# Q, K and V projections of the later pairs moved to split float32r matmuls, with alternating context buffers and a reordered pair schedule

A Trainium2 kernel in raw Bass, reviewed for correctness before it was run.

## The reference

~~~python
import numpy as np
import jax
import jax.numpy as jnp
def _softmax(x, axis=-1):
    return jax.nn.softmax(x, axis=axis)
def _gelu(x):
    return jax.nn.gelu(x, approximate=True)
def _silu(x):
    return jax.nn.silu(x)
def _sigmoid(x):
    return jax.nn.sigmoid(x)
def _layernorm(x, axis=-1, eps=1e-05):
    m = jnp.mean(x, axis=axis, keepdims=True)
    v = jnp.var(x, axis=axis, keepdims=True)
    return (x - m) / jnp.sqrt(v + eps)
def _scatter_add(tgt, idx, src, axis=0):
    return tgt.at[idx].add(src)
def _segment_sum(src, seg, n):
    return jax.ops.segment_sum(src, seg, n)
kernel_name = 'mk_flamingo_gated_d1_seqx_r4_573a83'
def setup_inputs(seed: int=0):
    np.random.seed(seed)
    _w = jnp.asarray
    def _rec_inputs():
        import jax
        import jax.numpy as jnp
        _rk = jax.random.key(seed)
        x = -0.0002928 + 1 * jax.random.normal(jax.random.fold_in(_rk, 1), (16, 128, 256), jnp.float32)
        _lenS = 128 - jax.random.randint(jax.random.fold_in(_rk, 7), (16,), 0, max(1, 128 // 4) + 1, jnp.int32)
        _lenS2 = 128 - jax.random.randint(jax.random.fold_in(_rk, 8), (16,), 0, max(1, 128 // 4) + 1, jnp.int32)
        _ctx_1024P = jax.random.normal(jax.random.fold_in(_rk, 11), (16, 16, 256), jnp.float32)
        _ctx_1024c = jax.random.dirichlet(jax.random.fold_in(_rk, 511), 0.3 * jnp.ones((16,), jnp.float32), (16, 128))
        _ctx_1024t = jnp.einsum('bsk,bkd->bsd', _ctx_1024c, _ctx_1024P)
        _ctx_1024t = _ctx_1024t * jax.lax.rsqrt(jnp.mean(jnp.square(_ctx_1024t)) + 1e-12) * 0.953939
        ctx_1024 = -1.39393e-06 + 0.999914 * (_ctx_1024t + 0.3 * jax.random.normal(jax.random.fold_in(_rk, 611), (16, 128, 256), jnp.float32))
        _g = jax.random.normal(jax.random.fold_in(_rk, 9001), (2, 1), jnp.float32)
        _g = jnp.sign(_g) * jnp.maximum(jnp.abs(_g), 1.0) + (_g == 0) * 1.0
        g_xattn = _g[0]
        g_ffn = _g[1]
        return (x, ctx_1024, g_xattn, g_ffn)
    x, ctx_1024, g_xattn, g_ffn = _rec_inputs()
    def _L0_xattn_setup():
        import jax, jax.numpy as jnp
        import numpy as np
        D_MODEL = 256
        NHEAD = 16
        D_HEAD = D_MODEL // NHEAD
        B, L = (2, 512)
        key = jax.random.key(seed)
        ks = jax.random.split(key, 11)
        s = 1.0 / np.sqrt(D_MODEL)
        return {'Q': jax.random.normal(ks[0], (B, L, D_MODEL), jnp.float32), 'K': jax.random.normal(ks[1], (B, L, D_MODEL), jnp.float32), 'V': jax.random.normal(ks[2], (B, L, D_MODEL), jnp.float32), 'Wq': jax.random.normal(ks[3], (D_MODEL, D_MODEL), jnp.float32) * s, 'bq': jax.random.normal(ks[4], (D_MODEL,), jnp.float32) * 0.01, 'Wk': jax.random.normal(ks[5], (D_MODEL, D_MODEL), jnp.float32) * s, 'bk': jax.random.normal(ks[6], (D_MODEL,), jnp.float32) * 0.01, 'Wv': jax.random.normal(ks[7], (D_MODEL, D_MODEL), jnp.float32) * s, 'bv': jax.random.normal(ks[8], (D_MODEL,), jnp.float32) * 0.01, 'Wo': jax.random.normal(ks[9], (D_MODEL, D_MODEL), jnp.float32) * s, 'bo': jax.random.normal(ks[10], (D_MODEL,), jnp.float32) * 0.01}
    _L0_xattn_all = _L0_xattn_setup()
    _L0_xattn_in = {k: v for k, v in _L0_xattn_all.items() if k in ('Wq', 'bq', 'Wk', 'bk', 'Wv', 'bv', 'Wo', 'bo')}
    del _L0_xattn_all
    def _L0_ffn_setup():
        import jax, jax.numpy as jnp
        import numpy as np
        B, T, D = (2, 256, 256)
        E = 16
        H = 512
        K = 2
        HS = H * 2
        key = jax.random.key(seed)
        ks = jax.random.split(key, 16)
        s = 0.02
        f32 = jnp.float32
        return {'x': jax.random.normal(ks[0], (B, T, D), f32), 'Wg': jax.random.normal(ks[1], (D, E), f32) * s, 'W1': jax.random.normal(ks[2], (E, D, H), f32) * s, 'b1': jax.random.normal(ks[3], (E, H), f32) * s, 'W11': jax.random.normal(ks[4], (E, D, H), f32) * s, 'b11': jax.random.normal(ks[5], (E, H), f32) * s, 'W2': jax.random.normal(ks[6], (E, H, D), f32) * s, 'b2': jax.random.normal(ks[7], (E, D), f32) * s, 'Ws1': jax.random.normal(ks[8], (D, HS), f32) * s, 'bs1': jax.random.normal(ks[9], (HS,), f32) * s, 'Ws11': jax.random.normal(ks[10], (D, HS), f32) * s, 'bs11': jax.random.normal(ks[11], (HS,), f32) * s, 'Ws2': jax.random.normal(ks[12], (HS, D), f32) * s, 'bs2': jax.random.normal(ks[13], (D,), f32) * s}
    _L0_ffn_all = _L0_ffn_setup()
    _L0_ffn_in = {k: v for k, v in _L0_ffn_all.items() if k in ('Wg', 'W1', 'b1', 'W11', 'b11', 'W2', 'b2', 'Ws1', 'bs1', 'Ws11', 'bs11', 'Ws2', 'bs2')}
    del _L0_ffn_all
    return {'x': x, 'ctx_1024': ctx_1024, 'g_xattn': g_xattn, 'g_ffn': g_ffn, 'L0_xattn_Wq': _L0_xattn_in['Wq'], 'L0_xattn_bq': _L0_xattn_in['bq'], 'L0_xattn_Wk': _L0_xattn_in['Wk'], 'L0_xattn_bk': _L0_xattn_in['bk'], 'L0_xattn_Wv': _L0_xattn_in['Wv'], 'L0_xattn_bv': _L0_xattn_in['bv'], 'L0_xattn_Wo': _L0_xattn_in['Wo'], 'L0_xattn_bo': _L0_xattn_in['bo'], 'L0_ffn_Wg': _L0_ffn_in['Wg'], 'L0_ffn_W1': _L0_ffn_in['W1'], 'L0_ffn_b1': _L0_ffn_in['b1'], 'L0_ffn_W11': _L0_ffn_in['W11'], 'L0_ffn_b11': _L0_ffn_in['b11'], 'L0_ffn_W2': _L0_ffn_in['W2'], 'L0_ffn_b2': _L0_ffn_in['b2'], 'L0_ffn_Ws1': _L0_ffn_in['Ws1'], 'L0_ffn_bs1': _L0_ffn_in['bs1'], 'L0_ffn_Ws11': _L0_ffn_in['Ws11'], 'L0_ffn_bs11': _L0_ffn_in['bs11'], 'L0_ffn_Ws2': _L0_ffn_in['Ws2'], 'L0_ffn_bs2': _L0_ffn_in['bs2']}
def reference(x, ctx_1024, g_xattn, g_ffn, L0_xattn_Wq, L0_xattn_bq, L0_xattn_Wk, L0_xattn_bk, L0_xattn_Wv, L0_xattn_bv, L0_xattn_Wo, L0_xattn_bo, L0_ffn_Wg, L0_ffn_W1, L0_ffn_b1, L0_ffn_W11, L0_ffn_b11, L0_ffn_W2, L0_ffn_b2, L0_ffn_Ws1, L0_ffn_bs1, L0_ffn_Ws11, L0_ffn_bs11, L0_ffn_Ws2, L0_ffn_bs2):
    import jax
    import jax.numpy as jnp
    def _L0_xattn_ref(Q, K, V, Wq, bq, Wk, bk, Wv, bv, Wo, bo):
        import jax, jax.numpy as jnp
        import numpy as np
        D_MODEL = 256
        NHEAD = 16
        D_HEAD = D_MODEL // NHEAD
        B, L = (2, 512)
        b, l, _ = Q.shape
        q = (Q @ Wq.T + bq).reshape(b, l, NHEAD, D_HEAD)
        k = (K @ Wk.T + bk).reshape(b, l, NHEAD, D_HEAD)
        v = (V @ Wv.T + bv).reshape(b, l, NHEAD, D_HEAD)
        scale = jnp.asarray(1.0 / np.sqrt(D_HEAD), q.dtype)
        scores = jnp.einsum('bqhd,bkhd->bhqk', q, k) * scale
        attn = jax.nn.softmax(scores, axis=-1)
        out = jnp.einsum('bhqk,bkhd->bqhd', attn, v)
        out = out.reshape(b, l, D_MODEL)
        return out @ Wo.T + bo
    def _L0_ffn_ref(x, Wg, W1, b1, W11, b11, W2, b2, Ws1, bs1, Ws11, bs11, Ws2, bs2):
        import jax, jax.numpy as jnp
        import numpy as np
        B, T, D = (2, 256, 256)
        E = 16
        H = 512
        K = 2
        HS = H * 2
        b, t, d = x.shape
        xf = x.reshape(b * t, d)
        n = xf.shape[0]
        logits = xf @ Wg
        _, topi = jax.lax.top_k(logits, K)
        mask = jnp.zeros((n, E), bool).at[jnp.arange(n)[:, None], topi].set(True)
        gates = jax.nn.softmax(jnp.where(mask, logits, -jnp.inf), axis=-1)
        y = jnp.zeros_like(xf)
        for e in range(E):
            h = jax.nn.silu(xf @ W1[e] + b1[e]) * (xf @ W11[e] + b11[e])
            y = y + (h @ W2[e] + b2[e]) * gates[:, e, None]
        z = jax.nn.silu(xf @ Ws1 + bs1) * (xf @ Ws11 + bs11) @ Ws2 + bs2
        return (y + z).reshape(b, t, d)
    x = x + jnp.tanh(g_xattn[0]) * _L0_xattn_ref(_layernorm(x, axis=-1), ctx_1024, ctx_1024, L0_xattn_Wq, L0_xattn_bq, L0_xattn_Wk, L0_xattn_bk, L0_xattn_Wv, L0_xattn_bv, L0_xattn_Wo, L0_xattn_bo)
    x = x + jnp.tanh(g_ffn[0]) * _L0_ffn_ref(_layernorm(x, axis=-1), L0_ffn_Wg, L0_ffn_W1, L0_ffn_b1, L0_ffn_W11, L0_ffn_b11, L0_ffn_W2, L0_ffn_b2, L0_ffn_Ws1, L0_ffn_bs1, L0_ffn_Ws11, L0_ffn_bs11, L0_ffn_Ws2, L0_ffn_bs2)
    return x
_drawn_inputs = setup_inputs
def setup_inputs(seed=0):
    import zlib
    import numpy as np
    out = dict(_drawn_inputs(seed))
    spreads = {}
    factors = {'L0_xattn_bq': 8.0,
     'L0_xattn_bk': 64.0,
     'L0_xattn_bv': 8.0,
     'L0_xattn_bo': 7.651,
     'L0_ffn_Wg': 3.183,
     'L0_ffn_W1': 3.88,
     'L0_ffn_b1': 8.0,
     'L0_ffn_W11': 3.843,
     'L0_ffn_b11': 8.0,
     'L0_ffn_W2': 3.826,
     'L0_ffn_b2': 4.583,
     'L0_ffn_bs1': 39.689,
     'L0_ffn_bs11': 39.864,
     'L0_ffn_bs2': 3.114}
    for name, (base, spread) in spreads.items():
        noise = np.random.default_rng([zlib.crc32(name.encode()), seed]).standard_normal(out[name].shape)
        drawn = base * np.exp(spread * noise) if base else spread * noise
        out[name] = jnp.asarray(drawn.astype(out[name].dtype))
    for name, factor in factors.items():
        out[name] = (out[name] * factor).astype(out[name].dtype)
    return out
~~~

## The kernel before

This version passed the check below.

Parts that the change does not touch are left out, as marked.

~~~python
from contextlib import ExitStack
import concourse.bass as bass
from concourse import mybir
P = 128
F32 = mybir.dt.float32
F32R = mybir.dt.float32r
I32 = mybir.dt.int32
U32 = mybir.dt.uint32
ALU = mybir.AluOpType
ACT = mybir.ActivationFunctionType
AX = mybir.AxisListType
TILES = 16
D = 256
DC = D // P
CTX = 128
NH = 16
DH = D // NH
HG = P // DH
RT = 2
RH = HG // RT
CW = 2 * DH
E = 16
HID = 512
HC = HID // P
SHID = 1024
SC = SHID // P
HALVES = SHID // HID
EPS = 1e-5
SCALE = DH ** -0.5
PAIRS = TILES // 2
UNITS = 4
TOKENS = TILES * P
TOPK = 2
BLOCKS = (TOPK * TOKENS + E * (P - 1)) // P
ROWS = BLOCKS * P
XBUFS = 4
AHEAD = 6
LOOPED = (BLOCKS - 1 - AHEAD) // 4 * 4
ITEMS = E + 2
USLOTS = 2
WSLOTS = 3
UCOLS = 2 * DC * HID
DCOLS = HC * D
BCOLS = 2 * HID + D
ZROWS = WSLOTS * DCOLS // D
ZDMAS = -(-BLOCKS // ZROWS)
GROUP = 4
PIECES = 2 * (PAIRS - 4)
GATHERS = 8
NEXT_PIECES = 4
PAD = TILES // 2
EARLY = 2 * (PAIRS - 1)
WARM = 10
C_ID, C_TRI, C_ONE, C_HM = 0, P, 2 * P, 3 * P
C_IE = C_HM + HG
C_IB = C_IE + E
C_IT = C_IB + BLOCKS
CONSTS = C_IT + TILES
B_Q, B_K, B_V, B_S1, B_S11 = 0, DC, 2 * DC, 3 * DC, 3 * DC + SC
BIASES = 3 * DC + 2 * SC
def flamingo_layer(nc, x, ctx_t, attn_w, col_bias, bo, g_xattn, g_ffn, w_gate, up_w, down_w, expert_bias,
                   bs2, consts, out):
    es = ExitStack()
    with es:
        def sb(name, shape, dt=F32):
            return es.enter_context(nc.sbuf_tensor(name, shape, dt))
        def sem(name):
            return es.enter_context(nc.semaphore(name))
        sorted_x = nc.dram_tensor("sorted_x", (ROWS, D), F32, kind="Internal").ap()
        sorted_y = nc.dram_tensor("sorted_y", (ROWS, D), F32, kind="Internal").ap()
        big = es.enter_context(nc.psum_tensor("big", [P, 2, 2, 512], F32))
        mid = es.enter_context(nc.psum_tensor("mid", [P, 2, 512], F32))
        work = es.enter_context(nc.psum_tensor("work", [P, 512], F32))
        last = es.enter_context(nc.psum_tensor("last", [P, 512], F32))
# ... lines 75 to 108 left out
        ARENA = 16128
# ... lines 110 to 134 left out
        taken[0] -= (4 * TILES + BLOCKS) * E
        blocks_at = taken[0]
        hb1 = part(2 * HID).rearrange("p (s n) -> p s n", s=2)
        hb11 = part(2 * HID).rearrange("p (s n) -> p s n", s=2)
        gg = part(2 * HID).rearrange("p (s n) -> p s n", s=2)
        gT = part(2 * HID).rearrange("p (s c n) -> p s c n", s=2, c=HC)
        xs = part(XBUFS * D).rearrange("p (s n) -> p s n", s=XBUFS)
        ysb = part(2 * D).rearrange("p (s n) -> p s n", s=2)
        raw = part(2 * UCOLS).rearrange("p (s n) -> p s n", s=2)
        gs_hi = u_hi[:, 0, 0:2 * 512].rearrange("p (s n) -> p s n", s=2)
        gs_lo = u_lo[:, 0, 0:2 * 512].rearrange("p (s n) -> p s n", s=2)
        d_hi, d_lo = u_hi[:, 0, 2 * 512:UCOLS], u_lo[:, 0, 2 * 512:UCOLS]
        zeros = oh[:, 0:PAD, :].rearrange("p t e -> p (t e)")
        last_bank = (last, work, mid[:, 0, :], mid[:, 1, :])
        raw_first = dring[:, 1:WSLOTS, :].rearrange("p s n -> p (s n)")
        yg_a = xf_all[:, :, :].rearrange("p (t k) n -> p t k n", k=TOPK)
        yg_b = arena[:, blocks_at:blocks_at + GATHERS * TOPK * D].rearrange("p (t k n) -> p t k n", t=GATHERS, k=TOPK)
        xfs = sb("xfs", [P, 2, D])
        xfT = sb("xfT", [P, DC, 2 * P])
        wg_pad = sb("wg_pad", [P, DC, P])
        stats = sb("stats", [P, 2, 6])
        mv1 = sb("mv1", [P, 2, 2])
        mv2 = sb("mv2", [P, 2, 2])
        ve1 = sb("ve1", [P, 2])
        ve2 = sb("ve2", [P, 2])
        rs1 = sb("rs1", [P, 2])
        rs2 = sb("rs2", [P, 2])
        nm1 = sb("nm1", [P, 2])
        nm2 = sb("nm2", [P, 2])
        off1 = sb("off1", [P, 2])
        off2 = sb("off2", [P, 2])
        mhalf = sb("mhalf", [P, 1])
        carrier = sb("carrier", [P, 1])
        pool_mark = sb("pool_mark", [P, 1])
        head_mask = sb("head_mask", [P, RH])
        nmax = sb("nmax", [P, 2, HG])
        rsum = sb("rsum", [P, 2, HG])
        rinv = sb("rinv", [P, 2, HG])
        gT_ready = sem("gT_ready")
        kT_ready = sem("kT_ready")
        qT_ready = sem("qT_ready")
        xfT_kept = sem("xfT_kept")
        xfT_ps = sem("xfT_ps")
        xfT_ready = sem("xfT_ready")
        xnT_ps = sem("xnT_ps")
        xnT_ready = sem("xnT_ready")
        xsT_ready = sem("xsT_ready")
        ident_loaded = sem("ident_loaded")
        const_loaded = sem("const_loaded")
        bias_loaded = sem("bias_loaded")
        x_first_loaded = sem("x_first_loaded")
        x_second_loaded = sem("x_second_loaded")
# ... lines 187 to 299 left out
        LAST = PAIRS - 1
        @block.sync
        def _(sp):
            sp.dma_start(x_all[:, 0, :], x[:, 0, :]).then_inc(x_first_loaded, 16)
            sp.dma_start(const[:, C_ID:C_ID + P], consts[:, C_ID:C_ID + P]).then_inc(ident_loaded, 16)
            sp.dma_start(wqkvo[:, 1], attn_w[:, 1]).then_inc(k_w_loaded, 16)
            sp.dma_start(bias[:, :], col_bias).then_inc(bias_loaded, 16)
            sp.dma_start(wqkvo[:, 2], attn_w[:, 2]).then_inc(v_w_loaded, 16)
            sp.dma_start(const[:, C_ID + P:CONSTS], consts[:, C_ID + P:CONSTS]).then_inc(const_loaded, 16)
            sp.dma_start(x_all[:, 2:4, :], x[:, 2:4, :]).then_inc(x_next_loaded, 16)
# ... lines 310 to 315 left out
            def load_raw(i):
                sp.dma_start(raw[:, i % 2, :], up_w[i]).then_inc(raw_odd if i % 2 else raw_even, 16)
            def load_down(i):
                done = w_odd if i % 2 else w_even
                sp.dma_start(dring[:, i % WSLOTS, :], down_w[i]).then_inc(done, 16)
                if 0 < i <= E:
                    sp.dma_start(bring[:, i % WSLOTS, :], expert_bias[i - 1].partition_broadcast(P)).then_inc(done, 16)
            sp.wait_ge(exps_done, 1)
            sp.wait_ge(xs_zero, 1)
            for r in range(0, BLOCKS, ZROWS):
                n = min(ZROWS, BLOCKS - r)
                sp.dma_start(sorted_x[r * P:(r + n) * P, :].rearrange("(p t) n -> p t n", p=P),
                             dring[:, :, :].rearrange("p s (t n) -> p (s t) n", n=D)[:, 0:n, :]).then_inc(zeroed, 16)
            sp.wait_ge(ctx_loaded, 48)
            sp.wait_ge(zeroed, 16 * ZDMAS)
            sp.dma_start(raw_first, up_w[0]).then_inc(raw_first_loaded, 16)
# ... lines 332 to 355 left out
            for i in range(3, ITEMS):
                sp.wait_ge(split_done, i - 1)
                load_raw(i)
                sp.wait_ge(w_odd if i % 2 else w_even, 32 * (i // 2))
                if i == 3:
                    sp.wait_ge(z_ps, TILES)
# ... lines 362 to 370 left out
        def _(pe):
            mm, tr = nc.tensor.matmul, nc.tensor.transpose
            def project_xnT(j, bank=work):
                pe.wait_ge(xn_ready, 2 * j + 2)
                for b in range(2):
                    for c in range(DC):
                        i = tr(bank[:, (2 * c + b) * P:(2 * c + b + 1) * P], xn[:, b, c * P:(c + 1) * P], ident)
                i.then_inc(xnT_ps, 1)
            def project(w, src, done, bank):
                for m in range(DC):
                    for c in range(DC):
                        i = mm(bank[:, m * 2 * P:(m + 1) * 2 * P], wqkvo[:, w, c, m * P:(m + 1) * P], src[:, c, :],
                               start=(c == 0), stop=(c == DC - 1))
                i.then_inc(done, 1)
            def project_k(j):
                pe.wait_ge(ctx_loaded, 16 * j + 16)
                project(1, ctxT_1 if isinstance(j, int) and j == 1 else ctxT, k_ps, work)
            def project_q(j, bank=work):
                pe.wait_ge(xnT_ready, j + 1)
                project(0, xnT, q_ps, bank)
            def project_v(j, bank=work, halves=range(2)):
                src = ctxT_1 if isinstance(j, int) and j == 1 else ctxT
                for b in halves:
                    for c in range(DC):
                        i = mm(bank[:, b * D:(b + 1) * D], src[:, c, b * CTX:(b + 1) * CTX], wqkvo[:, 2, c, :],
                               start=(c == 0), stop=(c == DC - 1))
                if 1 in halves:
                    i.then_inc(v_ps, 1)
            def scores(j, u):
                b, m = divmod(u, 2)
                n = 4 * j + u
                pe.wait_ge(kblk_ready, n + 1)
                if u < DC:
                    pe.wait_ge(qT_ready, DC * j + u + 1)
                if not (isinstance(n, int) and n < 2):
                    pe.wait_ge(exps_done, n - 1)
                for r in range(RT):
                    strip = slice(r * P // RT, (r + 1) * P // RT)
                    i = mm(big[:, u % 2, r, :], qT[strip, m, b * P:(b + 1) * P],
                           kblk[strip, u % 2, :, :].rearrange("p h k -> p (h k)"), start=True, stop=True)
                i.then_inc(scores_ready, 1)
# ... lines 412 to 422 left out
            def weigh_values(j, u, slot):
# ... lines 424 to 433 left out
                i.then_inc(av_ready, 1)
            def project_out(j, b, bank=work):
                pe.wait_ge(heads_copied, 4 * j + 2 * b + 2)
                for m in range(DC):
                    i = mm(bank[:, 0:D], outT[:, 2 * b + m, :], wqkvo[:, 3, m, :], start=(m == 0), stop=(m == DC - 1))
                i.then_inc(o_ps, 1)
            def transpose_xf(j):
                pe.wait_ge(xf_ready, 2 * j + 2)
                for b in range(2):
                    for c in range(DC):
                        i = tr(work[:, (2 * c + b) * P:(2 * c + b + 1) * P], xfs[:, b, c * P:(c + 1) * P], ident)
                i.then_inc(xfT_ps, 1)
            def router(j):
                pe.wait_ge(xfT_ready, j + 1)
                for b in range(2):
                    for c in range(DC):
                        i = mm(work[:, b * P:(b + 1) * P], xfT[:, c, b * P:(b + 1) * P], wg_pad[:, c, :],
                               start=(c == 0), stop=(c == DC - 1))
                i.then_inc(lg_ps, 1)
            def pair(j, slot, ahead, ahead2, behind):
                for u in range(UNITS):
                    if behind and u == 0:
                        pe.wait_ge(lg_taken, j - 1) if not isinstance(j, int) or j > 1 else pe.wait_ge(xnT_ready, j + 2)
                        project_out(j - 1, 0)
                    if u < 2:
                        scores(j, u + 2)
                    elif ahead:
                        scores(j + 1, u - 2)
                    if behind and u == 1:
                        pe.wait_ge(kT_ready, DC * j + 2 * DC) if ahead else pe.wait_ge(o_taken, 2 * j - 1)
                        project_out(j - 1, 1)
                    if not behind and u == 0:
                        pe.wait_ge(v_copied, j + 2)
                        project_xnT(j + 1)
                    if ahead and behind and u == 2:
                        pe.wait_ge(qT_ready, DC * j + 2 * DC)
                        project_v(j + 1)
                    if ahead2 and u == 3:
                        pe.wait_ge(xfT_ready, j) if behind else pe.wait_ge(qT_ready, DC * j + 2 * DC)
                        project_xnT(j + 2)
                    transpose_probs(j, u)
                    if ahead and u == 0:
                        pe.wait_ge(o_taken, 2 * j - 1) if behind else pe.wait_ge(xnT_ready, j + 2)
                        project_k(j + 1)
                    if ahead and u == 1:
                        pe.wait_ge(o_taken, 2 * j) if behind else pe.wait_ge(kT_ready, DC * j + 2 * DC)
                        project_q(j + 1)
                    if behind and u == 2:
                        pe.wait_ge(v_copied, j + 2) if ahead else pe.wait_ge(o_taken, 2 * j)
                        transpose_xf(j - 1)
                    if behind and u == 3:
                        if ahead2:
                            pe.wait_ge(xnT_ready, j + 3)
                        router(j - 1)
                    weigh_values(j, u, slot)
# ... lines 489 to 492 left out
            project_xnT(0, mid[:, 0, :])
            pe.wait_ge(k_w_loaded, 16)
            project_k(0)
            pe.wait_ge(q_w_loaded, 16)
            project_q(0, last)
            pe.wait_ge(v_w_loaded, 16)
            project_v(0, mid[:, 1, :], [0])
            scores(0, 0)
            scores(0, 1)
            project_v(0, mid[:, 1, :], [1])
            pe.wait_ge(kT_ready, DC)
            pe.wait_ge(ctx_loaded, 32)
            project_v(1)
            pe.wait_ge(o_w_loaded, 16)
            pe.wait_ge(const_loaded, 16)
            pe.wait_ge(wg_loaded, 16)
            pair(0, 0, True, True, False)
            pair(1, 1, True, True, True)
            with pe.Fori(1, LAST // 2) as i:
                for q in range(2):
                    pair(2 * i + q, q, True, True, True)
            pair(LAST - 1, 0, True, False, True)
            pair(LAST, 1, False, False, True)
            def shared_up(s, c, halves=range(2)):
                h, g = divmod(s, TILES // GROUP)
                n = HC * s + c
                if n >= 2 and 0 in halves:
                    pe.wait_ge(gsh_ready, n - 1)
                slot = (ITEMS - 1) % USLOTS if h else 0
                x_hi = [xfT_hi[:, k, GROUP * P * g:GROUP * P * (g + 1)] for k in range(DC)]
                x_lo = [xfT_lo[:, k, GROUP * P * g:GROUP * P * (g + 1)] for k in range(DC)]
# ... lines 524 to 559 left out
            pe.wait_ge(onehots_ready, 1)
            mm(mid[:, 1, 0:E], const[:, C_ONE:C_ONE + P], run[:, 0, PAD + TILES - 1, :], start=True, stop=True).then_inc(totals_ps, 1)
            mm(mid[:, 0, 0:E], const[:, C_TRI:C_TRI + P], run[:, 0, PAD + TILES - 1, :], start=True, stop=True).then_inc(rank_ps, 1)
            shared_up(0, 3)
            pe.wait_ge(xfT_kept, 4)
# ... lines 565 to 618 left out
            pe.wait_ge(z_taken, 3 * GROUP)
            def slot(n, q, rows, ahead):
                p = q % 2
                if ahead:
# ... lines 623 to 679 left out
        def _(act):
            act.dma_start(x_all[:, 1, :], x[:, 1, :]).then_inc(x_second_loaded, 16)
            act.dma_start(ctxT, ctx_t[0]).then_inc(ctx_loaded, 16)
            act.dma_start(wqkvo[:, 0], attn_w[:, 0]).then_inc(q_w_loaded, 16)
            act.wait_ge(ctx_loaded, 16)
            act.dma_start(ctxT_1, ctx_t[1]).then_inc(ctx_loaded, 16)
            act.dma_start(wqkvo[:, 3], attn_w[:, 3]).then_inc(o_w_loaded, 16)
            def exps(j, u):
                n = 4 * j + u
# ... lines 689 to 708 left out
            def round_xfT(j):
                act.wait_ge(xfT_ready, j + 1)
                nc.scalar.activation(xfT_hi[:, :, bass.ds(2 * P * j, 2 * P)], xfT[:, :, :], ACT.Copy).then_inc(xfT_hi_kept, 1)
            def norm_xf(j):
                act.wait_ge(ln2_rstd, 2 * j + 2)
                if not (isinstance(j, int) and j < 1):
                    act.wait_ge(xf_kept, 32 * j)
                    act.wait_ge(xfT_ps, j)
                for b in range(2):
                    nc.scalar.activation(xfs[:, b, :], x_all[:, 2 * j + b, :], ACT.Identity, bias=off2[:, b:b + 1],
                                         scale=rs2[:, b:b + 1]).then_inc(xf_ready, 1)
            def norm_xn(j):
                act.wait_ge(ln1_rstd, 2 * j + 2)
                act.wait_ge(xnT_ps, j)
                for b in range(2):
                    nc.scalar.activation(xn[:, b, :], x_all[:, 2 * j + b, :], ACT.Identity, bias=off1[:, b:b + 1],
                                         scale=rs1[:, b:b + 1]).then_inc(xn_ready, 1)
            def load_context(j):
                act.wait_ge(v_ps, j)
                act.dma_start(ctxT, ctx_t[j]).then_inc(ctx_loaded, 16)
            def pair(j, ahead, ahead2, behind, behind2):
                for u in range(UNITS):
                    copy_probs(j, u)
                    if behind2 and u == 0:
                        round_xfT(j - 2)
                    if u < 2:
                        exps(j, u + 2)
                    elif ahead:
                        exps(j + 1, u - 2)
                    copy_heads(j, u)
                    if behind and u == 1:
                        norm_xf(j - 1)
                    if ahead2 and u == 1:
                        norm_xn(j + 2)
                    if u == 2 and ahead2:
                        load_context(j + 2)
            act.wait_ge(bias_loaded, 16)
            exps(0, 0)
            act.wait_ge(gate_in_loaded, 32)
            nc.scalar.activation(tanh_g[:, :], gates_in[:, :], ACT.Tanh).then_inc(tanh_ready, 1)
            exps(0, 1)
            pair(0, True, True, False, False)
            pair(1, True, True, True, False)
            with act.Fori(2, LAST - 1) as j:
                pair(j, True, True, True, True)
            pair(LAST - 1, True, False, True, True)
            pair(LAST, False, False, False, True)
            act.wait_ge(raw_odd, 16)
            for n in range(NEXT_PIECES):
                part = slice(n * UCOLS // NEXT_PIECES, (n + 1) * UCOLS // NEXT_PIECES)
                nc.scalar.activation(u_hi[:, 1, part], raw_first[:, part], ACT.Copy).then_inc(next_hi, 1)
            def shared_silu(s, c):
                n = HC * s + c
                o = B_S1 + HC * (s // (TILES // GROUP)) + c
                act.wait_ge(sh_ps, n + 1)
                if n >= 2:
                    act.wait_ge(gsh_ready, n - 1)
                nc.scalar.activation(sil[:, c % 2, :], big[:, c % 2, 0, :], ACT.Silu, bias=bias[:, o:o + 1]) \
                    .then_inc(silu_ready, 1)
# ... lines 768 to 787 left out
            def store_rows(b, p):
                act.wait_ge(y_ready, b + 1)
                act.dma_start(sorted_y[bass.ds(b * P, P), :], ysb[:, p, :]).then_inc(y_st_odd if p else y_st_even, 16)
            def slot(n, q, rows, store, ahead):
                if rows:
                    load_rows(n + AHEAD, (q + AHEAD) % XBUFS)
# ... lines 794 to 829 left out
        def _(dve):
# ... lines 831 to 837 left out
            def carry():
                v.memset(carrier[:, :], 0.0)
            def norm_var(src, mv, ve, nm, b, done):
                carry()
                link(v.bn_stats(stats[:, b, :], src))
                carry()
                link(v.bn_aggr(mv[:, b, :], stats[:, b, :]))
                if nm is not None:
                    v.tensor_scalar(nm[:, b:b + 1], mv[:, b, 0:1], -1.0, None, ALU.mult)
                v.tensor_scalar(ve[:, b:b + 1], mv[:, b, 1:2], EPS, None, ALU.add).then_inc(done, 1)
            def ln1_stats(j, b):
                if not (isinstance(j, int) and j < 1):
                    dve.wait_ge(ln1_rstd, 2 * j)
                norm_var(x_all[:, 2 * j + b, :], mv1, ve1, None if isinstance(j, int) and j < 2 else nm1, b, ln1_var)
            def ln1_apply(j, b):
# ... lines 853 to 855 left out
                v.tensor_scalar(xn[:, b, :], x_all[:, 2 * j + b, :], mv1[:, b, 0:1], rs1[:, b:b + 1],
                                ALU.subtract, ALU.mult).then_inc(xn_ready, 1)
            def add_attention(j, b, bank=work):
                n = 2 * j + b
                dve.wait_ge(o_ps, n + 1)
# ... lines 861 to 869 left out
            def ln2_apply(j, b):
# ... lines 871 to 874 left out
                v.tensor_scalar(xfs[:, b, :], x_all[:, n, :], mv2[:, b, 0:1], rs2[:, b:b + 1],
                                ALU.subtract, ALU.mult).then_inc(xf_ready, 1)
            def row_max(j, u):
                n = 4 * j + u
# ... lines 879 to 887 left out
            def normalise_upper(j, u):
                dve.wait_ge(rinv_ready, 4 * j + u + 1)
                v.tensor_tensor(probs[:, u % 2, 4:HG, :], probs[:, u % 2, 4:HG, :],
                                rinv[:, u % 2, 4:HG].unsqueeze(2).to_broadcast([P, HG - 4, CTX]), ALU.mult).then_inc(upper_ready, 1)
            def copy_upper(j, u):
                n = 4 * j + u
                dve.wait_ge(av_ready, n)
                dve.wait_ge(pt_ready, 2 * n + 2)
                v.tensor_copy(pT[:, 1, :, :].rearrange("p h q -> p (h q)"), mid[:, 1, :]).then_inc(pt_copied, 1)
            def copy_xnT(j, bank=work):
                dve.wait_ge(xnT_ps, j + 1)
                if not (isinstance(j, int) and j < 1):
                    dve.wait_ge(q_ps, j)
                v.tensor_copy(xnT.rearrange("p c n -> p (c n)"), bank[:, :]).then_inc(xnT_ready, 1)
            def copy_k(j):
                dve.wait_ge(k_ps, j + 1)
                if not (isinstance(j, int) and j < 1):
                    dve.wait_ge(kblk_ready, 4 * j)
                for m in range(DC):
                    v.tensor_scalar(kT[:, m, :], work[:, m * 2 * P:(m + 1) * 2 * P], bias[:, B_K + m:B_K + m + 1], None, ALU.add) \
                        .then_inc(kT_ready, 1)
            def copy_q(j, bank=work):
                dve.wait_ge(q_ps, j + 1)
                if not (isinstance(j, int) and j < 1):
                    dve.wait_ge(scores_ready, 4 * j)
                for m in range(DC):
                    v.tensor_scalar(qT[:, m, :], bank[:, m * 2 * P:(m + 1) * 2 * P], bias[:, B_Q + m:B_Q + m + 1], SCALE,
                                    ALU.add, ALU.mult).then_inc(qT_ready, 1)
            def copy_v(j, slot, bank=work):
                dve.wait_ge(v_ps, j + 1)
                if not (isinstance(j, int) and j < 2):
                    dve.wait_ge(av_ready, 4 * j - 4)
                v.tensor_copy(vpad[:, slot, :, :, :].rearrange("p u (s a) (b c) -> p (u s) (a b) c", a=2, b=2)[:, :, 0::3, :],
                              bank[:, :].rearrange("p (s a c) -> p s a c", a=2, c=DH)).then_inc(v_copied, 1)
            def copy_xfT(j):
                dve.wait_ge(xfT_ps, j + 1)
                if not (isinstance(j, int) and j < 1):
                    dve.wait_ge(lg_ps, j)
                    dve.wait_ge(xfT_kept, j)
                v.tensor_copy(xfT[:, :, :].rearrange("p c n -> p (c n)"), work[:, :]).then_inc(xfT_ready, 1)
            def choose_copy(j):
                dve.wait_ge(lg_ps, j + 1)
                v.tensor_copy(logits[:, :, :], work[:, 0:2 * P].rearrange("p (b e) -> p b e", b=2)[:, :, 0:E]) \
                    .then_inc(lg_taken, 1)
            def choose(j):
                dve.wait_ge(lg_taken, j + 1)
                if not (isinstance(j, int) and j < 1):
                    dve.wait_ge(choice_kept, j if not isinstance(j, int) else min(j, LAST - 1))
                carry()
                for b in range(2):
# ... lines 938 to 992 left out
            def pair(j, slot, ahead, behind, ahead2):
                for u in range(UNITS):
# ... lines 995 to 1008 left out
                    elif ahead:
                        row_inv(j + 1, 0)
                    if not behind and u == 0:
                        copy_xnT(j + 1)
                    if behind and u < 2:
                        ln2_stats(j - 1, u)
                    if ahead2 and u == 0:
                        ln1_stats(j + 2, 0)
                    if ahead and u < 2:
                        (copy_k, copy_q)[u](j + 1)
                    if ahead2 and u == 1:
                        ln1_stats(j + 2, 1)
                    if ahead and behind and u == 2:
                        copy_v(j + 1, 1 - slot)
                    if behind and u == 2:
                        copy_xfT(j - 1)
                    if behind and u == 3:
                        choose_copy(j - 1)
                        choose(j - 1)
            v.memset(oh[:, 0:PAD, :], 0.0).then_inc(warm_zero, 1)
            v.memset(run[:, :, 0:PAD, :], 0.0)
            v.memset(pre[:, :, :], 0.0)
            v.memset(mhalf[:, :], -0.5).then_inc(half_ready, 1)
            v.memset(wg_pad[:, :, :], 0.0).then_inc(wg_zero, 1)
            v.memset(vpad, 0.0).then_inc(vpad_zero, 1)
            dve.wait_ge(x_first_loaded, 16)
            ln1_stats(0, 0)
            dve.wait_ge(x_second_loaded, 16)
            ln1_stats(0, 1)
# ... lines 1038 to 1059 left out
            LINKS = 2 * (2 * 2 + 2 * 2 + 1)
# ... lines 1061 to 1068 left out
            def copy_rows(b, p):
                dve.wait_ge(xs_ps, b + 1)
                if not (isinstance(b, int) and b < 2):
                    dve.wait_ge(up_ps, b - 1)
                v.tensor_copy(xsT_hi[:, p, :], work[:, 0:D]).then_inc(rows_hi, 1)
                dve.wait_ge(rows_hi, b + 1)
                v.tensor_tensor(xsT_lo[:, p, :], work[:, 0:D], xsT_hi[:, p, :], ALU.subtract).then_inc(xsT_ready, 1)
            def shared_hidden(s, chunks):
                for c in chunks:
# ... lines 1078 to 1084 left out
            def add_shared(s, tiles=range(GROUP)):
                h, g = divmod(s, TILES // GROUP)
                for t in tiles:
# ... lines 1088 to 1090 left out
                    if h > 0 and g > 1:
                        dve.wait_ge(combined, min(tile + 1, TILES - GROUP - 1) if g == 2 else tile + 1)
                    bank = last_bank[t] if h > 0 else zbank[t % 2]
                    v.scalar_tensor_tensor(out=x_all[:, tile, :], in0=bank[:, 0:D], scalar=tanh_g[:, 1:2],
# ... lines 1095 to 1111 left out
            count_last().then_inc(onehots_ready, 1)
            v.tensor_tensor(gtmp[:, 0, :], top2[:, 1, :], top2[:, 0, :], ALU.subtract).then_inc(gate_exp_in, 1)
            shared_hidden(0, [2])
            def r3(i):
                return rt[:, i, :].rearrange("p (t e) -> p t e", t=TILES)
            ROUND = float(1 << 23)
            AT = E // 2
# ... lines 1119 to 1183 left out
            def add_out_bias(b, p):
                slot = slot_of(b)
                dve.wait_ge(down_ps, b + 1)
                if not (isinstance(b, int) and b < 2):
                    dve.wait_ge(y_st_odd if p else y_st_even, 8 * (b - p))
                v.tensor_tensor(ysb[:, p, :], mid[:, 1, 0:D], bring[:, slot, 2 * HID:BCOLS], ALU.add).then_inc(y_ready, 1)
            dve.wait_ge(table_ready, 1)
            def slot(n, q, rows, ahead):
                p = q % 2
                if ahead:
# ... lines 1194 to 1213 left out
            def keep_rest(n):
                h, c = divmod(n, HC)
                dve.wait_ge(gs_hi_ready, n + 1)
                v.tensor_tensor(gs_lo[:, n % 2, :], gshT[:, h % 2, c, :], gs_hi[:, n % 2, :], ALU.subtract).then_inc(gs_lo_ready, 1)
            shared_hidden(4, [0])
            add_out_bias(BLOCKS - 1, (BLOCKS - 1) % 2)
# ... lines 1220 to 1252 left out
        def _(pool):
            g = nc.gpsimd
            def rstd1(j, tiles=slice(0, 2)):
                early = isinstance(j, int) and j < 2
                pool.wait_ge(ln1_var, 2 * j + tiles.stop)
# ... lines 1258 to 1265 left out
                i.then_inc(ln1_rstd, n)
            def rstd2(j, tiles=slice(0, 2)):
                late = isinstance(j, int) and j >= LAST - 1
                pool.wait_ge(ln2_var, 2 * j + tiles.stop)
# ... lines 1270 to 1289 left out
            def bias_x(j):
                pool.wait_ge(xn_ready, 2 * j + 2)
                rows = x_all[:, bass.ds(2 * j, 2), :]
                g.tensor_tensor(rows, rows, bo_g.unsqueeze(1).to_broadcast([P, 2, D]), ALU.add).then_inc(x_biased, 1)
            def normalise(j, u):
                n = 4 * j + u
                pool.wait_ge(rinv_ready, n + 1)
                heads = 4 if isinstance(j, int) and j == LAST and u > 0 else HG
                g.tensor_tensor(probs[:, u % 2, 0:heads, :], probs[:, u % 2, 0:heads, :],
                                rinv[:, u % 2, 0:heads].unsqueeze(2).to_broadcast([P, heads, CTX]), ALU.mult).then_inc(probs_ready, 1)
            def keep_xfT(j):
                part = bass.ds(2 * P * j, 2 * P)
                if isinstance(j, int) and j >= LAST - 1:
                    pool.wait_ge(xfT_ready, j + 1)
                    g.tensor_tensor(xfT_hi[:, :, part], xfT[:, :, :],
                                    const[:, C_ONE:C_ONE + 1].unsqueeze(2).to_broadcast([P, DC, 2 * P]),
                                    ALU.mult).then_inc(xfT_hi_kept, 1)
                pool.wait_ge(xfT_hi_kept, j + 1)
                g.tensor_tensor(xfT_lo[:, :, part], xfT[:, :, :], xfT_hi[:, :, part], ALU.subtract).then_inc(xfT_kept, 1)
            def keep_choice(j):
                pool.wait_ge(choice_ready, j + 1)
                part = bass.ds(2 * j, 2)
                g.tensor_copy(top2[:, :, part], top8[:, :, 0:TOPK].rearrange("p b k -> p k b"))
                g.tensor_copy(idxf[:, :, part], idx8[:, :, 0:TOPK].rearrange("p b k -> p k b")).then_inc(choice_kept, 1)
            def split(before, source, slot, part, parts):
                n = bass.ds(part * (UCOLS // parts), UCOLS // parts)
                g.tensor_copy(u_hi[:, slot, n], source[:, n]).then_inc(hi_done, 1)
                pool.wait_ge(hi_done, before + 1)
                ins = g.tensor_tensor(u_lo[:, slot, n], source[:, n], u_hi[:, slot, n], ALU.subtract)
                if isinstance(part, int) and part == parts - 1:
                    ins.then_inc(split_done, 1)
            def pair(j, ahead, behind, ahead2, behind2, split_first=False):
                def piece(n):
                    pool.wait_ge(raw_first_loaded, 16)
                    split(2 * (j - 2) + n, raw_first, 0, 2 * (j - 2) + n, PIECES)
                for u in range(UNITS):
                    if u == 0:
                        spread_keys(j, UNITS - 1)
                        if split_first:
                            piece(0)
                    elif ahead:
                        spread_keys(j + 1, u - 1)
                    if u < UNITS - 1:
                        normalise(j, u + 1)
                    elif ahead:
                        normalise(j + 1, 0)
                    if isinstance(j, int) and j == LAST and u < 2:
                        rstd2(j - 1, slice(u, u + 1))
                    elif behind and u == 1:
                        rstd2(j - 1)
                    if behind2 and u == 0:
                        keep_xfT(j - 2)
                        keep_choice(j - 2)
                    if ahead2 and u == 1:
                        rstd1(j + 2)
                    if u == 2:
                        bias_x(j)
                        if split_first:
                            piece(1)
            g.memset(dring[:, :, :], 0.0).then_inc(xs_zero, 1)
            pool.wait_ge(half_ready, 1)
            for b in range(2):
                rstd1(0, slice(b, b + 1))
            pool.wait_ge(const_loaded, 16)
            g.tensor_tensor(head_mask[:, :], const[:, C_HM:C_HM + RH], const[:, C_HM + RH:C_HM + HG], ALU.add).then_inc(mask_ready, 1)
            pool.wait_ge(mask_ready, 1)
            spread_keys(0, 0)
            spread_keys(0, 1)
            spread_keys(0, 2)
            rstd1(1)
            pool.wait_ge(bo_loaded, 16)
            pool.wait_ge(tanh_ready, 1)
# ... lines 1362 to 1390 left out
            def split_expert(i, slot):
                pool.wait_ge(raw_odd if slot else raw_even, 8 * i + (8 if slot else 0))
                end = pool.value_load(blk_end[0:1, bass.ds(i - USLOTS - 1, 1)], min_val=1, max_val=BLOCKS)
                pool.wait_ge(up_ps, end)
# ... lines 1395 to 1404 left out
            for t in range(0, TILES, GROUP):
                rows = x_all[:, t:t + GROUP, :]
                g.tensor_tensor(rows, rows, bs2_bc[:, :].unsqueeze(1).to_broadcast([P, GROUP, D]), ALU.add).then_inc(bs2_added, 1)
            pool.wait_ge(up_ps, BLOCKS)
            pool.wait_ge(w_odd, 32 * (ITEMS // 2 - 1) + 16)
            g.tensor_copy(d_hi, dring[:, (ITEMS - 1) % WSLOTS, :]).then_inc(d_hi_done, 1)
            pool.wait_ge(d_hi_done, 1)
            g.tensor_tensor(d_lo, dring[:, (ITEMS - 1) % WSLOTS, :], d_hi, ALU.subtract).then_inc(d_split, 1)
            pool.wait_ge(y_st_even, 16 * ((BLOCKS + 1) // 2))
            pool.wait_ge(y_st_odd, 16 * (BLOCKS // 2))
# ... lines 1415 to 1422 left out
def kernel(x, ctx_1024, g_xattn, g_ffn, L0_xattn_Wq, L0_xattn_bq, L0_xattn_Wk, L0_xattn_bk, L0_xattn_Wv, L0_xattn_bv,
# ... lines 1424 to 1427 left out
    from concourse.bass_utils import run_bass_kernel_spmd
    def rows(w):
        w = np.asarray(w)
        return w.reshape(w.shape[0] // P, P, w.shape[1]).transpose(1, 0, 2)
# ... lines 1432 to 1464 left out
    for name, a in ins.items():
        arrays[f"{name}_dram"] = a = np.ascontiguousarray(a)
        args.append(nc.dram_tensor(f"{name}_dram", a.shape, mybir.dt.from_np(a.dtype), kind="ExternalInput").ap())
    args.append(nc.dram_tensor("out_dram", (P, TILES, D), F32, kind="ExternalOutput").ap())
# ... lines 1469 to 1472 left out
~~~

## The change

From pair 3 on, the Q, K and V projections stop using plain fp32 matmuls. They use three float32r products instead: high by high, high by low and low by high. GpSimd splits the projection weights once during pairs 0 and 1, and VectorE splits each context and each transposed `xn`. The split data sits in `u_hi`/`u_lo` slot 1 and in `xsT_hi`/`xsT_lo`, which are not needed until the expert phase. Contexts alternate between `ctxT` and `ctxT_1` so that each arrives early enough to be split, and TensorE transposes `xn` earlier in the last unit to hide the longer copy.

~~~diff
--- before.py
+++ after.py
@@ -50,8 +50,10 @@
 NEXT_PIECES = 4
 PAD = TILES // 2
 EARLY = 2 * (PAIRS - 1)
 WARM = 10
+ROUNDED = 3
+WR = 3 * DC * D
 C_ID, C_TRI, C_ONE, C_HM = 0, P, 2 * P, 3 * P
 C_IE = C_HM + HG
 C_IB = C_IE + E
 C_IT = C_IB + BLOCKS
@@ -143,8 +145,11 @@
         raw = part(2 * UCOLS).rearrange("p (s n) -> p s n", s=2)
         gs_hi = u_hi[:, 0, 0:2 * 512].rearrange("p (s n) -> p s n", s=2)
         gs_lo = u_lo[:, 0, 0:2 * 512].rearrange("p (s n) -> p s n", s=2)
         d_hi, d_lo = u_hi[:, 0, 2 * 512:UCOLS], u_lo[:, 0, 2 * 512:UCOLS]
+        wr_hi, wr_lo = [u[:, 1, 0:WR].rearrange("p (w c n) -> p w c n", w=3, c=DC) for u in (u_hi, u_lo)]
+        ctx_hi, ctx_lo = [u[:, 1, WR:UCOLS].rearrange("p (c n) -> p c n", c=DC) for u in (u_hi, u_lo)]
+        xnT_hi, xnT_lo = xsT_hi[:, :, :], xsT_lo[:, :, :]
         zeros = oh[:, 0:PAD, :].rearrange("p t e -> p (t e)")
         last_bank = (last, work, mid[:, 0, :], mid[:, 1, :])
         raw_first = dring[:, 1:WSLOTS, :].rearrange("p s n -> p (s n)")
         yg_a = xf_all[:, :, :].rearrange("p (t k) n -> p t k n", k=TOPK)
@@ -170,8 +175,13 @@
         nmax = sb("nmax", [P, 2, HG])
         rsum = sb("rsum", [P, 2, HG])
         rinv = sb("rinv", [P, 2, HG])
         gT_ready = sem("gT_ready")
+        w_hi_done = sem("w_hi_done")
+        w_split = sem("w_split")
+        ctx_hi_done = sem("ctx_hi_done")
+        ctx_split = sem("ctx_split")
+        xnT_hi_done = sem("xnT_hi_done")
         kT_ready = sem("kT_ready")
         qT_ready = sem("qT_ready")
         xfT_kept = sem("xfT_kept")
         xfT_ps = sem("xfT_ps")
@@ -381,20 +391,43 @@
                     for c in range(DC):
                         i = mm(bank[:, m * 2 * P:(m + 1) * 2 * P], wqkvo[:, w, c, m * P:(m + 1) * P], src[:, c, :],
                                start=(c == 0), stop=(c == DC - 1))
                 i.then_inc(done, 1)
+            def rounded(j):
+                return not isinstance(j, int) or j >= ROUNDED
+            def project_rounded(w, hi, lo, done):
+                for m in range(DC):
+                    for c in range(DC):
+                        bank = work[:, m * 2 * P:(m + 1) * 2 * P]
+                        w_hi, w_lo = wr_hi[:, w, c, m * P:(m + 1) * P], wr_lo[:, w, c, m * P:(m + 1) * P]
+                        mm(bank, w_hi, hi[:, c, :], start=(c == 0), stop=False)
+                        mm(bank, w_hi, lo[:, c, :], start=False, stop=False)
+                        i = mm(bank, w_lo, hi[:, c, :], start=False, stop=(c == DC - 1))
+                i.then_inc(done, 1)
             def project_k(j):
-                pe.wait_ge(ctx_loaded, 16 * j + 16)
-                project(1, ctxT_1 if isinstance(j, int) and j == 1 else ctxT, k_ps, work)
+                if rounded(j):
+                    pe.wait_ge(ctx_split, j - ROUNDED + 1)
+                    project_rounded(1, ctx_hi, ctx_lo, k_ps)
+                else:
+                    pe.wait_ge(ctx_loaded, 16 * j + 16)
+                    project(1, ctxT_1 if j == 1 else ctxT, k_ps, work)
             def project_q(j, bank=work):
                 pe.wait_ge(xnT_ready, j + 1)
-                project(0, xnT, q_ps, bank)
+                if rounded(j):
+                    project_rounded(0, xnT_hi, xnT_lo, q_ps)
+                else:
+                    project(0, xnT, q_ps, bank)
             def project_v(j, bank=work, halves=range(2)):
                 src = ctxT_1 if isinstance(j, int) and j == 1 else ctxT
                 for b in halves:
                     for c in range(DC):
-                        i = mm(bank[:, b * D:(b + 1) * D], src[:, c, b * CTX:(b + 1) * CTX], wqkvo[:, 2, c, :],
-                               start=(c == 0), stop=(c == DC - 1))
+                        o, rows = bank[:, b * D:(b + 1) * D], slice(b * CTX, (b + 1) * CTX)
+                        if rounded(j):
+                            mm(o, ctx_hi[:, c, rows], wr_hi[:, 2, c, :], start=(c == 0), stop=False)
+                            mm(o, ctx_hi[:, c, rows], wr_lo[:, 2, c, :], start=False, stop=False)
+                            i = mm(o, ctx_lo[:, c, rows], wr_hi[:, 2, c, :], start=False, stop=(c == DC - 1))
+                        else:
+                            i = mm(o, src[:, c, rows], wqkvo[:, 2, c, :], start=(c == 0), stop=(c == DC - 1))
                 if 1 in halves:
                     i.then_inc(v_ps, 1)
             def scores(j, u):
                 b, m = divmod(u, 2)
@@ -454,8 +487,11 @@
                 for u in range(UNITS):
                     if behind and u == 0:
                         pe.wait_ge(lg_taken, j - 1) if not isinstance(j, int) or j > 1 else pe.wait_ge(xnT_ready, j + 2)
                         project_out(j - 1, 0)
+                    if behind and ahead2 and u == 3:
+                        pe.wait_ge(xfT_ready, j)
+                        project_xnT(j + 2)
                     if u < 2:
                         scores(j, u + 2)
                     elif ahead:
                         scores(j + 1, u - 2)
@@ -467,10 +503,10 @@
                         project_xnT(j + 1)
                     if ahead and behind and u == 2:
                         pe.wait_ge(qT_ready, DC * j + 2 * DC)
                         project_v(j + 1)
-                    if ahead2 and u == 3:
-                        pe.wait_ge(xfT_ready, j) if behind else pe.wait_ge(qT_ready, DC * j + 2 * DC)
+                    if ahead2 and not behind and u == 3:
+                        pe.wait_ge(qT_ready, DC * j + 2 * DC)
                         project_xnT(j + 2)
                     transpose_probs(j, u)
                     if ahead and u == 0:
                         pe.wait_ge(o_taken, 2 * j - 1) if behind else pe.wait_ge(xnT_ready, j + 2)
@@ -507,8 +543,9 @@
             pe.wait_ge(const_loaded, 16)
             pe.wait_ge(wg_loaded, 16)
             pair(0, 0, True, True, False)
             pair(1, 1, True, True, True)
+            pe.wait_ge(w_split, 3)
             with pe.Fori(1, LAST // 2) as i:
                 for q in range(2):
                     pair(2 * i + q, q, True, True, True)
             pair(LAST - 1, 0, True, False, True)
@@ -722,13 +759,15 @@
                 act.wait_ge(xnT_ps, j)
                 for b in range(2):
                     nc.scalar.activation(xn[:, b, :], x_all[:, 2 * j + b, :], ACT.Identity, bias=off1[:, b:b + 1],
                                          scale=rs1[:, b:b + 1]).then_inc(xn_ready, 1)
-            def load_context(j):
-                act.wait_ge(v_ps, j)
-                act.dma_start(ctxT, ctx_t[j]).then_inc(ctx_loaded, 16)
-            def pair(j, ahead, ahead2, behind, behind2):
+            def load_context(j, slot):
+                act.wait_ge(k_ps, j)
+                act.dma_start(ctxT_1 if slot else ctxT, ctx_t[j]).then_inc(ctx_loaded, 16)
+            def pair(j, slot, ahead, ahead2, behind, behind2):
                 for u in range(UNITS):
+                    if u == 1 and ahead2:
+                        load_context(j + 2, slot)
                     copy_probs(j, u)
                     if behind2 and u == 0:
                         round_xfT(j - 2)
                     if u < 2:
@@ -739,21 +778,20 @@
                     if behind and u == 1:
                         norm_xf(j - 1)
                     if ahead2 and u == 1:
                         norm_xn(j + 2)
-                    if u == 2 and ahead2:
-                        load_context(j + 2)
             act.wait_ge(bias_loaded, 16)
             exps(0, 0)
             act.wait_ge(gate_in_loaded, 32)
             nc.scalar.activation(tanh_g[:, :], gates_in[:, :], ACT.Tanh).then_inc(tanh_ready, 1)
             exps(0, 1)
-            pair(0, True, True, False, False)
-            pair(1, True, True, True, False)
-            with act.Fori(2, LAST - 1) as j:
-                pair(j, True, True, True, True)
-            pair(LAST - 1, True, False, True, True)
-            pair(LAST, False, False, False, True)
+            pair(0, 0, True, True, False, False)
+            pair(1, 1, True, True, True, False)
+            with act.Fori(1, LAST // 2) as i:
+                for q in range(2):
+                    pair(2 * i + q, q, True, True, True, True)
+            pair(LAST - 1, 0, True, False, True, True)
+            pair(LAST, 1, False, False, False, True)
             act.wait_ge(raw_odd, 16)
             for n in range(NEXT_PIECES):
                 part = slice(n * UCOLS // NEXT_PIECES, (n + 1) * UCOLS // NEXT_PIECES)
                 nc.scalar.activation(u_hi[:, 1, part], raw_first[:, part], ACT.Copy).then_inc(next_hi, 1)
@@ -897,9 +935,21 @@
             def copy_xnT(j, bank=work):
                 dve.wait_ge(xnT_ps, j + 1)
                 if not (isinstance(j, int) and j < 1):
                     dve.wait_ge(q_ps, j)
-                v.tensor_copy(xnT.rearrange("p c n -> p (c n)"), bank[:, :]).then_inc(xnT_ready, 1)
+                if isinstance(j, int) and j < ROUNDED:
+                    v.tensor_copy(xnT.rearrange("p c n -> p (c n)"), bank[:, :]).then_inc(xnT_ready, 1)
+                    return
+                v.tensor_copy(xnT_hi.rearrange("p c n -> p (c n)"), bank[:, :]).then_inc(xnT_hi_done, 1)
+                dve.wait_ge(xnT_hi_done, j - ROUNDED + 1)
+                v.tensor_tensor(xnT_lo.rearrange("p c n -> p (c n)"), bank[:, :], xnT_hi.rearrange("p c n -> p (c n)"),
+                                ALU.subtract).then_inc(xnT_ready, 1)
+            def round_context(j, slot):
+                dve.wait_ge(ctx_loaded, 16 * j + 16)
+                v.tensor_copy(ctx_hi, ctxT_1 if slot else ctxT).then_inc(ctx_hi_done, 1)
+            def keep_context(j, slot):
+                dve.wait_ge(ctx_hi_done, j - ROUNDED + 1)
+                v.tensor_tensor(ctx_lo, ctxT_1 if slot else ctxT, ctx_hi, ALU.subtract).then_inc(ctx_split, 1)
             def copy_k(j):
                 dve.wait_ge(k_ps, j + 1)
                 if not (isinstance(j, int) and j < 1):
                     dve.wait_ge(kblk_ready, 4 * j)
@@ -1019,10 +1069,14 @@
                     if ahead2 and u == 1:
                         ln1_stats(j + 2, 1)
                     if ahead and behind and u == 2:
                         copy_v(j + 1, 1 - slot)
+                    if behind and ahead2 and u == 2:
+                        round_context(j + 2, slot)
                     if behind and u == 2:
                         copy_xfT(j - 1)
+                    if behind and ahead2 and u == 2:
+                        keep_context(j + 2, slot)
                     if behind and u == 3:
                         choose_copy(j - 1)
                         choose(j - 1)
             v.memset(oh[:, 0:PAD, :], 0.0).then_inc(warm_zero, 1)
@@ -1317,8 +1371,12 @@
                 pool.wait_ge(hi_done, before + 1)
                 ins = g.tensor_tensor(u_lo[:, slot, n], source[:, n], u_hi[:, slot, n], ALU.subtract)
                 if isinstance(part, int) and part == parts - 1:
                     ins.then_inc(split_done, 1)
+            def split_projection(n, before):
+                g.tensor_copy(wr_hi[:, n], wqkvo[:, n]).then_inc(w_hi_done, 1)
+                pool.wait_ge(w_hi_done, before + 1)
+                g.tensor_tensor(wr_lo[:, n], wqkvo[:, n], wr_hi[:, n], ALU.subtract).then_inc(w_split, 1)
             def pair(j, ahead, behind, ahead2, behind2, split_first=False):
                 def piece(n):
                     pool.wait_ge(raw_first_loaded, 16)
                     split(2 * (j - 2) + n, raw_first, 0, 2 * (j - 2) + n, PIECES)
@@ -1345,8 +1403,17 @@
                     if u == 2:
                         bias_x(j)
                         if split_first:
                             piece(1)
+                    if isinstance(j, int) and j == 0 and u == 2:
+                        pool.wait_ge(k_w_loaded, 16)
+                        split_projection(1, 0)
+                    if isinstance(j, int) and j == 1 and u == 0:
+                        pool.wait_ge(q_w_loaded, 16)
+                        split_projection(0, 1)
+                    if isinstance(j, int) and j == 1 and u == 2:
+                        pool.wait_ge(v_w_loaded, 16)
+                        split_projection(2, 2)
             g.memset(dring[:, :, :], 0.0).then_inc(xs_zero, 1)
             pool.wait_ge(half_ready, 1)
             for b in range(2):
                 rstd1(0, slice(b, b + 1))
~~~

## The check

The check is the build for the chip, then a run in the instruction-level simulator with its race detector on. The run must end, and the outputs must be finite and agree with the reference within bounds. The ways it can end:

A. it passes
B. a data race: two accesses to the same memory (SBUF, PSUM or DRAM) that nothing orders, a PSUM bank conflict among them
C. a semaphore race: a wait that different increments can meet, or an increment or clear that is not ordered with a wait and can change what the wait sees
D. deadlock or hang: instructions wait on each other for ever, whether the build finds the cycle, the simulator stops, or the run times out
E. NaN or inf turns up in an output or on the way
F. wrong values: finite, but they differ from the reference by more than the check allows
G. a read of memory that was never written or still holds another tile's data, or an access out of bounds
H. the build refuses the kernel: no space, an operand or instruction that the hardware rules do not allow, or a check of the builder such as low-precision accumulation
I. the chip stops the program with an error

## The review, before the run

The risks, in order, are reuse of borrowed buffers, the two context buffers, the schedule change, accumulation flags, and numerics.

**Context buffers.** Pair j loads context j+2 into slot j%2, and VectorE reads the same slot.
- `load_context(j, slot)` waits `k_ps >= j`, so `project_k(j-1)` is done.
- Load 2 overwrites context 0. `k_ps >= 2` follows `project_v(0)` in PE order.
- Load 3 overwrites context 1. `project_k(1)` and `project_v(1)` precede `project_k(2)`.
- Load 4 overwrites context 2. `project_v(2)` (pair 1, u=2) precedes `project_k(3)` (pair 2, u=0).
- Load 5 overwrites context 3, which VectorE read. `project_k(4)` waited for `ctx_split >= 2`, and `keep_context(3)` gave 1.

**`ctx_loaded`.** Each load is issued only after a projection whose inputs waited for the previous load, except loads 0 and 1 (load 1 stands behind `act.wait_ge(ctx_loaded, 16)`). Two DMAs therefore never race on the count: 48 is waited for before load 3 is issued, and 64 before load 4.

**`ctx_hi`/`ctx_lo`, single buffer.** `round_context(j+2)` follows `copy_v(j+1, 1 - slot)`, which waits `v_ps >= j+2`. Both readers, `project_k(j+1)` and `project_v(j+1)`, are finished by then. The splits cover contexts 3 to 7, giving five increments. `project_k(3)` waits for 1 and `project_k(7)` for 5. `project_v` needs no wait of its own, because `project_k` of the same pair ran earlier.

**Weights.** `w_hi_done` is waited at 1, 2 and 3, and `w_split` ends at 3. PE waits for 3 before its loop. The first rounded projection is number 3, in pair 2, since `project_k(2)` has the int 2, below `ROUNDED`. GpSimd's pairs 0 and 1 must be int calls because their flags differ. WR = 1536 and the context takes 512, which fills UCOLS = 2048 exactly.

**`xnT_hi`/`xnT_lo`.** `copy_xnT(j)` waits `q_ps >= j`, so `project_q(j-1)` has finished reading. `xnT_hi_done` orders the copy before the subtract. Only the subtract raises `xnT_ready`, so that count stays at one per pair and `work` is not released between the two PSUM reads.

**Reuse after attention.** Slot 0 takes the early pieces. ScalarE writes slot 1 only after its `pair(LAST, ...)`, whose head copies follow `project_v(7)` on PE. VectorE saw `q_ps` reach 8 before `copy_rows` writes `xsT_hi`.

**PE reorder.** At u=3 `project_xnT(j+2)` now precedes `scores(j+1, 1)`. It needs `xfT_ready >= j` (VectorE u=2) and `xn_ready` (ScalarE u=1). By the shown code neither needs those scores. `work` is free after `copy_xfT`, and the router still waits `xnT_ready >= j+3`.

**Possible cycle.** VectorE u=2 waits for a DMA that ScalarE issues at u=1. ScalarE needs `project_k(j+1)` from PE u=0, which needs nothing from VectorE u=2 of that pair. The wait is closed.

**Loops.** ScalarE now runs `Fori(1, LAST // 2)` with two pairs per trip, i = 1 and 2. That gives pairs 2 to 5, as before, and matches PE.

**Accumulation.** Each 256-column group starts once and stops once. The Trainium skill's PSUM page says a starting matmul clears the flags of the whole bank. The groups run one after another, so a finished neighbour loses nothing.

**Numerics.** Only low by low is dropped, the same scheme as the existing splits (`xsT_hi`/`xsT_lo`). The router matmul stays fp32. A top-2 flip needs a near tie and is unlikely.

**Shapes and dtypes.** `xsT_hi` is two slots of 256 and matches `[P, DC, 2P]`. All f32r operands are written by converting instructions. No SBUF is added, only five semaphores.

**Least trust:** `ctxT_1`, `xsT_hi` and slot 1 are now live across the whole attention phase, and their allocations are not shown. `ctxT_1` previously served only context 1. If it shares arena space with something written during the loop, the result is a race. Nothing visible suggests that.

A 0.81, B 0.06, C 0.01, D 0.03, E 0.01, F 0.04, G 0.01, H 0.03, I 0.00

Forecast: A

## The result

The version passed the check. It also gave the right result on a Trainium2 chip.

## An earlier try

An earlier version of this change failed with a semaphore race:

~~~text
SemaphoreRace: Activation (I-4168) increments semaphore 121:ctx_loaded from 32 to 48 and is not ordered after PE (I-434)'s wait for it >= 32, which can be met by Activation (I-4144) (incremented it to 32) and also by this update: on hardware the wait may pass after either.
~~~

From that version to this one:

~~~diff
--- before.py
+++ after.py
@@ -755,23 +755,23 @@
                     nc.scalar.activation(xfs[:, b, :], x_all[:, 2 * j + b, :], ACT.Identity, bias=off2[:, b:b + 1],
                                          scale=rs2[:, b:b + 1]).then_inc(xf_ready, 1)
             def norm_xn(j):
                 act.wait_ge(ln1_rstd, 2 * j + 2)
                 act.wait_ge(xnT_ps, j)
                 for b in range(2):
                     nc.scalar.activation(xn[:, b, :], x_all[:, 2 * j + b, :], ACT.Identity, bias=off1[:, b:b + 1],
                                          scale=rs1[:, b:b + 1]).then_inc(xn_ready, 1)
             def load_context(j, slot):
-                act.wait_ge(v_ps, j - 1)
+                act.wait_ge(k_ps, j)
                 act.dma_start(ctxT_1 if slot else ctxT, ctx_t[j]).then_inc(ctx_loaded, 16)
             def pair(j, slot, ahead, ahead2, behind, behind2):
                 for u in range(UNITS):
-                    if u == 0 and ahead2:
+                    if u == 1 and ahead2:
                         load_context(j + 2, slot)
                     copy_probs(j, u)
                     if behind2 and u == 0:
                         round_xfT(j - 2)
                     if u < 2:
                         exps(j, u + 2)
                     elif ahead:
                         exps(j + 1, u - 2)
                     copy_heads(j, u)
~~~

## Why

**What the earlier try decides.** The riskiest place is the count on `ctx_loaded`, shared by all context loads. Load 0 takes it to 16, load 1 to 32 and load 2 to 48. In the earlier version `load_context` waited `act.wait_ge(v_ps, j - 1)`. For load 2 that means `v_ps >= 1`, which `project_v(0, mid[:, 1, :], [1])` meets.

In PE order that projection stands before both waits for 32: `pe.wait_ge(ctx_loaded, 32)` in the prologue, and the `16 * j + 16` of `project_k(1)`. So load 2 could raise the count while PE had yet to pass a wait for load 1. That is the report: an increment "from 32 to 48" not ordered after "wait for it >= 32". The bytes of context 0 were already free; the fault lay in the count alone.

**What orders it now.** `act.wait_ge(k_ps, j)` asks load 2 for `k_ps >= 2`, which only `project_k(1)` gives. Both waits for 32 stand before its matmuls. The same holds later:
- Load 3 needs `k_ps >= 3`, and `project_k(2)` waited for 48.
- Load 4 needs `k_ps >= 4`. `project_k(3)` waited for `ctx_split >= 1`, which VectorE raises only after its own wait for 64.

The wait also guards the buffers, since each load overwrites the context two back. Waiting for one projection fewer, `j - 1`, would reopen the count at `u == 0`. That slip in `k_ps` was not run.

**Place of the load.** On ScalarE it moved from `u == 0` in the earlier try to `u == 1`. PE issues `project_k(j + 1)` in unit 0 of pair j, so its increment belongs to the unit before the wait. Whether the new wait would also have worked at `u == 0` was not run.

**Single `ctx_hi`/`ctx_lo`.** `round_context(j + 2, slot)` stands after `copy_v(j + 1, 1 - slot)`, which waits `v_ps >= j + 2`. `project_k(j + 1)` and `project_v(j + 1)` have then finished reading. Placed above `copy_v`, the rounding could overwrite operands that `project_v` still streams (not run).

**Split weights.** The first rounded projection is number 3, which PE issues in pair 2. `pe.wait_ge(w_split, 3)` stands before the loop that holds pair 2. GpSimd raises `w_split` three times, in pairs 0 and 1. Weights fill columns 0 to 1535 of slot 1 and the context 1536 to 2047, so the two writers do not overlap.

**Split `xnT`.** From number 3 on, `copy_xnT` reads the bank twice, and there only the subtract raises `xnT_ready`. A second increment on the first copy would let the router write `work` before the subtract has read it (not run).

**The moved transpose.** `project_xnT(j + 2)` now precedes `scores(j + 1, 1)` and waits `xfT_ready >= j`, from VectorE's unit 2. VectorE there waits for a DMA that ScalarE issues in unit 1, after PE's unit 0. The chain points backwards in every engine's order.

**Numbers.** Of the four products of high and low parts, only low by low is dropped. The run in the simulator and the run on the chip both agreed with the reference.

**Not settled.** SP also waits, `sp.wait_ge(ctx_loaded, 48)`. The printed lines do not show what orders load 3 after it. Load 3 is issued after `project_k(2)` waited for 48, so load 2 has landed before load 3 can add to the count; the passing run reported nothing there. The placement of `ctxT_1`, `xsT_hi` and `xsT_lo` is in lines left out. Only the earlier wait is tested by a failing run; the other orderings rest on reading and on one pass.

## On a chip

This version also gave the right result on a Trainium2 chip. The Trainium skill's DMA page says that two transfers in flight on one semaphore can meet a wait before the first has fully landed, and here the `k_ps` wait keeps loads 2 and later apart from the load before, while load 1 stands behind `act.wait_ge(ctx_loaded, 16)`.

## The review in hindsight

The forecast was right. The deciding step was "Each load is issued only after a projection whose inputs waited for the previous load", which is the property the earlier try lacked.

It leaves two things unstated. The numbers worked out were "48 is waited for before load 3 is issued, and 64 before load 4". The case of 32 before load 2, where the earlier try failed, was covered only by the general sentence. The two PE waits for 32 and the `project_k(1)` behind `k_ps >= 2` were there to be counted.

SP also holds a printed wait on the same semaphore, `sp.wait_ge(ctx_loaded, 48)`, and the review did not name it. The claim "Two DMAs therefore never race on the count" still holds there, since load 3 is issued after `project_k(2)` has waited for 48.

## What to carry to other kernels

When a load is moved earlier, check its semaphore apart from its buffer: the bytes may be free while an older wait on the same count has not yet passed. List every engine's waits on that count, and for each ask whether the next load's increment could help meet it before the load it stands for has landed. Gate the load on work that itself stood behind that wait or behind another wait for the same count (the issuer's own wait, as for load 1, serves too), not on work that only freed the buffer.
